# A change to a kernel

A Trainium2 kernel in raw Bass. Each change is traced through the code before it is run; then its result is given, and at the end why.

## The inputs

From the reference program:

~~~python
kernel_name = 'mk_flamingo_gated_d1_seqx_r8_0f966a'
~~~

The reference program's inputs, by name, type and shape:

~~~text
x: float32 [8, 256, 128]
ctx_1024: float32 [8, 64, 128]
g_xattn: float32 [1]
g_ffn: float32 [1]
L0_xattn_Wq: float32 [128, 128]
L0_xattn_Wkv: float32 [128, 256]
L0_xattn_Wout: float32 [128, 128]
L0_xattn_bout: float32 [128]
L0_ffn_Wg: float32 [128, 8]
L0_ffn_bg: float32 [8]
L0_ffn_W1: float32 [8, 128, 512]
L0_ffn_W2: float32 [8, 128, 512]
L0_ffn_W3: float32 [8, 512, 128]
~~~

## The kernel

This version passes the check below. Parts that the changes do not touch are left out, as marked.

~~~python
import concourse.bass as bass
from concourse import mybir
from contextlib import ExitStack
def flamingo_gated_block(nc, x, ctx, g_xattn, g_ffn, wq, wk, wv, wout, bout, wg, bg, w1, w2, w3,
                         slots_dram, answers_dram, out):
    fp32, bf16 = mybir.dt.float32, mybir.dt.bfloat16
    i32, u32 = mybir.dt.int32, mybir.dt.uint32
    ALU = mybir.AluOpType
    ACT = mybir.ActivationFunctionType
    AX = mybir.AxisListType
    B, N, D = x.shape
    M = ctx.shape[1]
    HEADS, HD = 16, 8
    PAIRS = HEADS // 2
    UP = 4
    UNITS = 2 * B
    KEYS = M + N
    T = B * N
    TILES = T // 128
    GROUPS = ((0, 1), (1, 1), (2, 2), (4, 2), (6, 2))
    GROUP_OF = [g for g, (_, n) in enumerate(GROUPS) for _ in range(n)]
    STORES = B // 2
    E, _, H = w1.shape
# ... lines 24 to 35 left out
    VB = 18
    VBLKS = 3 * PAIRS * 2
    VW = 32
    C_ID, C_IDX, C_W, C_MEAN, C_RSTD = D, D + 1, D + 3, D + 5, D + 7
    ROW = D + 8
# ... lines 41 to 45 left out
    with es:
        def sb(name, shape, dt=fp32):
            return es.enter_context(nc.sbuf_tensor(name, shape, dt))
        def sem(name):
            return es.enter_context(nc.semaphore(name))
        PS = es.enter_context(nc.psum_tensor("PS", [128, 8, 512], fp32))
        xs = sb("xs", [128, TILES, ROW])
        kst = sb("kst", [128, B * PAIRS * KEYS], bf16)
        qst = sb("qst", [128, B * PAIRS * N], bf16)
        pt = sb("pt", [128, 2, 2 * UP, 512])
        vp = sb("vp", [128, B * VBLKS * VB + VW])
        kp = sb("kp", [128, 3, B, KEYS], bf16)
        qp = sb("qp", [128, 3, B, N], bf16)
# ... lines 59 to 65 stand in the diff
        mean = sb("mean", [128, 128])
        bg2 = sb("bg2", [128, 2, E])
        gx = sb("gx", [128, 1])
        gf = sb("gf", [128, 1])
        tgx = sb("tgx", [128, 1])
        tgf = sb("tgf", [128, 1])
        ident = sb("ident", [128, 128])
# ... lines 73 to 83 left out
        veps = sb("veps", [128, TILES])
        rstd = sb("rstd", [128, TILES])
        veps2 = sb("veps2", [128, 2, 2])
        mx = sb("mx", [128, 2, 2, 2 * UP])
        mxb = sb("mxb", [128, 2, 2, 2, 2, UP], bf16)
        mrow = sb("mrow", [128, 2, N], bf16)
# ... lines 90 to 95 stand in the diff
        lab = sb("lab", [128, 2, 2, E], bf16)
        run = sb("run", [128, 2, E], bf16)
        run1 = sb("run1", [128, E], bf16)
# ... lines 99 to 106 left out
        pace = sb("pace", [128, 4])
        wt = sb("wt", [128, 2, 3, ST_TILES])
        ptf = pt[:, 1, :, :].rearrange("p b c -> p (b c)")
        hcat = ptf[:, 0:B * KEYS].rearrange("p (b k) -> p b k", k=KEYS)
        o = B * KEYS
        xn = [ptf[:, o + 2 * D * i:o + 2 * D * i + 2 * D].rearrange("p (t d) -> p t d", d=D) for i in range(2)]
        o += 4 * D
        ctxs = ptf[:, o:o + 4 * D].rearrange("p (t d) -> p t d", d=D)
        rq = [work[:, N * i:N * i + N] for i in range(3)]
        rk = [work[:, 3 * N + KEYS * i:3 * N + KEYS * i + KEYS] for i in range(3)]
# ... lines 117 to 123 stand in the diff
        def keys_of(r, g):
            b0, n = GROUPS[g]
            return kst[r, b0 * PAIRS * KEYS:(b0 + n) * PAIRS * KEYS].rearrange("p (g b k) -> p g b k", g=PAIRS, b=n)
# ... lines 127 to 159 left out
        small_in = sem("small_in")
        zeros_set = sem("zeros_set")
        vp_zeroed = sem("vp_zeroed")
        vp_set = sem("vp_set")
        fixed_set = sem("fixed_set")
        consts = sem("consts")
        cast = sem("cast")
        bias_scaled = sem("bias_scaled")
# ... lines 168 to 171 left out
        rstd_ready = sem("rstd_ready")
# ... lines 173 to 179 left out
        v_ready = sem("v_ready")
# ... lines 181 to 188 left out
        v_done = sem("v_done")
        stack_in = [sem(f"stack_in{g}") for g in range(len(GROUPS))]
# ... lines 191 to 200 left out
        ot_done = sem("ot_done")
        oT_ready = sem("oT_ready")
        rec_done = sem("rec_done")
        att_done = sem("att_done")
        attT_ready = sem("attT_ready")
        attT_done = sem("attT_done")
        y_ready = sem("y_ready")
        x1_done = sem("x1_done")
# ... lines 209 to 217 stand in the diff
        e01_done = sem("e01_done")
        pos_ready = sem("pos_ready")
        wts_done = sem("wts_done")
        dest_ready = sem("dest_ready")
        halfway = sem("halfway")
# ... lines 223 to 225 left out
        ex_in = [sem(f"ex_in{e}") for e in range(E)]
# ... lines 227 to 235 left out
        added = sem("added")
        stored = sem("stored")
# ... lines 238 to 244 stand in the diff
        AT_MAX = -2 * SL + 2
        AT_SPLIT = -SL
        AT_MT = -SL + 3
        AT_MROW = -SL + 4
# ... lines 249 to 255 left out
        AT_NORM = 2 * SL + 4
        AT_ATTT = 2 * SL + 6
        AT_ATTC = 2 * SL + 8
        AT_PROJ = 2 * SL + 10
# ... lines 260 to 279 stand in the diff
        def batch_due(tick, slot, at, late_at=None):
            U = due(tick, slot, at)
            if U in EVERY and U % 2 and (late_at is None or U // 2 < LATE):
                return U // 2
            if late_at is not None:
                U = due(tick, slot, late_at)
                if U in EVERY and U % 2 and U // 2 >= LATE:
                    return U // 2
# ... lines 288 to 297 stand in the diff
            bank = (7, 0, 1)[s] if e == E - 1 else 6 + e % 2
            return PS[0:n, bank, 128 * s:128 * s + D]
        def positions_at(b):
            return POS_LATE if b >= LATE else POS
# ... lines 302 to 336 left out
        def _(sp):
            def load_tokens(g):
                b0, n = GROUPS[g]
                sp.dma_start(xs[:, 2 * b0:2 * (b0 + n), 0:D], x_tiles(x)[:, 2 * b0:2 * (b0 + n), :]).then_inc(x_in[g], 16)
            load_tokens(0)
# ... lines 342 to 353 stand in the diff
            load_parts(sp, load_k, KPART, 0, (0,))
            load_parts(sp, load_q, QPART, 0, (1,))
            load_parts(sp, load_k, KPART, 0, (1,))
            load_parts(sp, load_q, QPART, 0, (2,))
# ... lines 358 to 361 left out
            def load_maxima(U):
                gp, i, g0 = place(U)
                sp.wait_ge(mrow_done, U + 1)
                sp.dma_start(queries_of(slice(FIXED, 128, 4 * RPD), gp)[:, g0:g0 + UP, i, :],
                             mrow[0:4 * UP, U % 2, :]).then_inc(m_in[U % 2], 16)
            def load_expert(e):
                if e >= 2:
                    sp.wait_ge(h_ready, HC * (e - 1))
                sp.dma_start(w1s[:, e % 2, :], w1[e]).then_inc(wx_in[e % 2], 16)
                sp.dma_start(w2s[:, e % 2, :], w2[e]).then_inc(wx_in[e % 2], 16)
                if e >= 2:
                    sp.wait_ge(yo_ready, ST_TILES * (e - 1))
                sp.dma_start(w3s[:, e % 2, :, :], w3[e].rearrange("(c p) d -> p c d", p=128)
                             ).then_inc(w3_in[e % 2], 16)
            def store_tokens(g):
                sp.wait_ge(x1_done, 2 * g + 2)
                sp.dma_start(x_tiles(out)[:, 4 * g:4 * g + 4, :], xs[:, 4 * g:4 * g + 4, 0:D]).then_inc(stored, 16)
# ... lines 379 to 399 left out
            for i in range(2):
                sp.wait_ge(sent[i], 16 * 4 * B // 2)
            sp.wait_ge(st_ready, UP * UNITS)
# ... lines 403 to 411 left out
            sp.wait_ge(stored, 16 * STORES)
            sp.wait_ge(added, 16 * ST_TILES * E)
        @block.gpsimd
        def _(pool):
            nc.gpsimd.memset(ident[:, :], 0.0).then_inc(consts, 1)
            pool.wait_ge(consts, 1)
# ... lines 418 to 423 stand in the diff
                b0, n = GROUPS[g]
                t0, t1 = 2 * b0, 2 * (b0 + n)
                pool.wait_ge(stat, 2 * t1)
                nc.gpsimd.tensor_scalar(veps[:, t0:t1], mv[:, t0:t1, 1], 1.0, EPS, ALU.mult, ALU.add
                                        ).then_inc(eps_added, 1)
                pool.wait_ge(eps_added, g + 1)
                nc.gpsimd.tensor_tensor(rstd[:, t0:t1], veps[:, t0:t1], half[:, 0:t1 - t0], ALU.pow
                                        ).then_inc(rstd_ready, 1)
            def third_parts(b):
                pool.wait_ge(q2_done, b + 1)
                nc.gpsimd.tensor_tensor(qp[:, 2, b, :], rq[b % 3], qp[:, 1, b, :], ALU.subtract).then_inc(q3_done, 1)
                pool.wait_ge(k2_done, b + 1)
                nc.gpsimd.tensor_tensor(kp[:, 2, b, :], rk[b % 3], kp[:, 1, b, :], ALU.subtract).then_inc(k3_done, 1)
            rstd_of(0)
            nc.gpsimd.memset(maskb[:, :], 0.0).then_inc(consts, 1)
            nc.gpsimd.memset(ones[:, :], 1.0).then_inc(consts, 1)
            nc.gpsimd.memset(halves[:, :, :], 0.0).then_inc(consts, 1)
            nc.gpsimd.memset(blank[:, :, :], 0.0).then_inc(consts, 1)
            rstd_of(1)
            pool.wait_ge(consts, 7)
            for i, p0 in enumerate((0, 64)):
                if i:
                    pool.wait_ge(consts, 9)
                mv_, hv = maskb[p0:p0 + 64, :], halves[p0:p0 + 64, :, :]
                nc.gpsimd.affine_select(out=mv_, in_=mv_, compare_op=ALU.is_ge, fill=MASKED, base=0,
                                        pattern=[[-1, 128]], channel_multiplier=1).then_inc(consts, 1)
                nc.gpsimd.affine_select(out=hv, in_=hv, compare_op=ALU.not_equal, fill=1.0, base=0,
                                        pattern=[[64, 2], [-1, 128]], channel_multiplier=1).then_inc(consts, 1)
            pool.wait_ge(consts, 11)
# ... lines 453 to 458 left out
            pool.wait_ge(vp_set, 4)
            rstd_of(2)
# ... lines 461 to 466 stand in the diff
                                    pattern=[[1, 128]], channel_multiplier=-1).then_inc(consts, 1)
            nc.gpsimd.iota(iotak[:, :, :], pattern=[[0, 4], [1, E]], base=0, channel_multiplier=0,
# ... lines 469 to 478 stand in the diff
                if b == 0:
                    pool.wait_ge(bias_scaled, 1)
                    pool.wait_ge(xn_ready, B)
                bv = bb[:, :]
# ... lines 483 to 486 left out
            def clear_slots(n):
                if n == 0:
                    pool.wait_ge(consts, N_CONSTS)
                nc.gpsimd.dma_start(slots.rearrange("(p n) c -> p n c", p=128)[:, CLEAR * n:CLEAR * n + CLEAR, :],
                                    blank[:, :, :]).then_inc(dram_zero, 16)
            def select(U, i):
                pool.wait_ge(exp_done, UP * U + UP // 2 * (i + 1))
                v = pt[:, U % 2, UP * i:UP * i + UP, :]
                last = v[:, :, 0:128].rearrange("p h (c q) -> p h c q", c=2)
                nc.gpsimd.affine_select(out=last, in_=last, compare_op=ALU.is_ge, fill=0.0, base=64,
                                        pattern=[[0, UP], [0, 2], [1, 64]], channel_multiplier=-1).then_inc(sel_done, 1)
                mid = v[:, :, 320:448]
                nc.gpsimd.affine_select(out=mid, in_=mid, compare_op=ALU.is_ge, fill=0.0, base=0,
                                        pattern=[[0, UP], [1, 128]], channel_multiplier=-1).then_inc(sel_done, 1)
            def norm_batch(b):
# ... lines 502 to 504 left out
                pool.wait_ge(eps_added, len(GROUPS) + b + 1)
                nc.gpsimd.tensor_tensor(beside(b, C_RSTD, 1)[:, :, 0], veps2[:, b % 2, :], half[:, 0:2], ALU.pow
                                        ).then_inc(rstd_ready, 1)
            def send_rows(b, n):
                k, t = n // 2, n % 2
                if n == 0:
                    if b == 0:
                        pool.wait_ge(dram_zero, 16 * (SLOTS // 128 // CLEAR))
                    pool.wait_ge(dest_ready, b + 1)
                    pool.wait_ge(rstd_ready, len(GROUPS) + b + 1)
                nc.gpsimd.indirect_dma_start(
                    out=slots, out_offset=bass.IndirectOffsetOnAxis(
                        ap=dest[:, b % 2, 2 * t + k:2 * t + k + 1], axis=0),
                    in_=xs[:, 2 * b + t, :], in_offset=None,
                    bounds_check=SLOTS - 1, oob_is_err=False).then_inc(sent[b % 2], 16)
            for tick in range(-1, UNITS + 7):
                for slot in range(SL):
# ... lines 522 to 526 left out
                        if (U := due(tick, slot, AT_SEL[i])) in EVERY:
                            select(U, i)
# ... lines 529 to 540 stand in the diff
                    pool.wait_ge(stored, 16 * STORES)
                else:
                    pool.wait_ge(added, 16 * ST_TILES * e)
                for s in range(ST_TILES):
                    pool.wait_ge(yr_done, ST_TILES * e + s + 1)
                    n = 128 if s < ST_TILES - 1 else LAST
                    nc.gpsimd.indirect_dma_start(
# ... lines 548 to 550 left out
                        bounds_check=T - 1, oob_is_err=False, compute_op=ALU.add).then_inc(added, 16)
        @block.scalar
        def _(act):
# ... lines 554 to 556 left out
            act.dma_start(xs[:, 4:8, 0:D], x_tiles(x)[:, 4:8, :]).then_inc(x_in[2], 16)
# ... lines 558 to 565 left out
            nc.scalar.copy(hcat[:, :, 0:M], PS[:, 7, :].rearrange("p (b m) -> p b m", m=M)).then_inc(ctxT_done, 1)
            def tokens_turned(b):
                act.wait_ge(tr_ready, b + 1)
                nc.scalar.copy(hcat[:, b, M:KEYS], PS[:, b % 2, 0:N]).then_inc(hT_ready, 1)
            tokens_turned(0)
            tokens_turned(1)
            for b in range(B):
                act.wait_ge(q_ready, b + 1)
                nc.scalar.copy(qp[:, 0, b, :], PS[:, 2 + b % 2, 0:N]).then_inc(q1_done, 1)
                act.wait_ge(k_ready, b + 1)
                nc.scalar.copy(kp[:, 0, b, :], PS[:, 4 + b % 2, 0:KEYS]).then_inc(k1_done, 1)
                act.wait_ge(rq_done, b + 1)
                nc.scalar.copy(qp[:, 1, b, :], rq[b % 3]).then_inc(q2_done, 1)
                act.wait_ge(v_ready, b + 1)
# ... lines 580 to 582 left out
                nc.scalar.copy(vplaces(0, 128, b, 0, 2), v[:, 0:256].rearrange("p (g q d) -> p g q d", q=2, d=HD))
                nc.scalar.copy(vplaces(64, 128, b, 2, 1),
                               PS[64:128, 6 + b % 2, 256:384].rearrange("p (g q d) -> p g q d", q=2, d=HD)
# ... lines 586 to 592 stand in the diff
                act.wait_ge(mT_ready, U + 1)
                if U >= 2:
                    act.wait_ge(m_in[U % 2], 16 * (U // 2))
                nc.scalar.copy(mrow[0:4 * UP, U % 2, :], MT[0:4 * UP, :]).then_inc(mrow_done, 1)
            def exponentials(U, p):
                if p == 0 and U >= 2:
                    act.wait_ge(pv_done, U - 1)
                act.wait_ge(st_ready, UP * U + p + 1)
                nc.scalar.activation(pt[:, U % 2, 2 * p:2 * p + 2, :], PS[:, 4:6, :], ACT.Exp, scale=SCALE
                                     ).then_inc(exp_done, 1)
            def values_out(V):
                act.wait_ge(pv_done, V + 1)
                if V == 0:
                    act.wait_ge(q3_done, B)
# ... lines 607 to 621 stand in the diff
                        if (U := due(tick, slot, AT_EXP + 4 * p)) in EVERY:
# ... lines 623 to 634 stand in the diff
                        if b == B - 1:
                            nc.scalar.activation(gate[:, 0, 0:1], tgf[:, :], ACT.Silu)
            def tokens_in(e):
# ... lines 638 to 640 left out
                nc.scalar.copy(xT[:, e % 2, :], PS[:, e % 2, 0:CAP]).then_inc(xT_done, 1)
            tokens_in(0)
            for e in range(E):
                for c in range(HC):
# ... lines 645 to 650 left out
                    nc.scalar.activation(gate[:, n % 2, :], PS[:, 2 + n % 2, 0:CAP], ACT.Silu).then_inc(gate_done, 1)
        @block.vector
        def _(dve):
            nc.vector.memset(zeros[:, :], 0.0).then_inc(zeros_set, 1)
            nc.vector.memset(vp[:, 0:B // 2 * VBLKS * VB], 0.0).then_inc(vp_zeroed, 1)
# ... lines 656 to 666 left out
            def norm_tokens(b):
                dve.wait_ge(rstd_ready, GROUP_OF[b] + 1)
# ... lines 669 to 689 left out
            stats_of(0)
            stats_of(1)
# ... lines 692 to 697 stand in the diff
            for b in range(B):
                parts(b)
                if b + 3 < B:
                    norm_tokens(b + 3)
# ... lines 702 to 707 stand in the diff
                a = 2 * (n % 2)
                nc.vector.tensor_reduce(mx[:, U % 2, 0, 2 * p:2 * p + 2], PS[:, a:a + 2, 0:192], axis=AX.X, op=ALU.max)
                nc.vector.tensor_reduce(mx[:, U % 2, 1, 2 * p:2 * p + 2], PS[:, a:a + 2, 192:512], axis=AX.X,
                                        op=ALU.max).then_inc(max_done, 1)
            def split_maxima(U, step):
                m = mx[:, U % 2, :, :].rearrange("p t (g q) -> p t q g", q=2)
                if step == 0:
                    dve.wait_ge(max_done, UP * (U + 1))
# ... lines 716 to 718 left out
                if step == 1:
                    dve.wait_ge(split_done, 2 * U + 1)
                    nc.vector.tensor_tensor(mxb[:, U % 2, :, :, 1, :], m, mxb[:, U % 2, :, :, 0, :], ALU.subtract
# ... lines 722 to 728 stand in the diff
                if b >= 2 and V % 2 == 0:
                    dve.wait_ge(attT_ready, b - 1)
                for t in range(2):
# ... lines 732 to 738 stand in the diff
            def tokens_norm(b, step):
                base = S_STAT + 4 * b
                if step == 0:
                    dve.wait_ge(y_ready, b + 1)
                    if b == 0:
# ... lines 744 to 751 stand in the diff
                        nc.vector.bn_stats(stats[:, i, :], xs[:, 2 * b + i, 0:D]).then_inc(stat, 1)
                if step == 2:
                    for i in range(2):
                        dve.wait_ge(stat, base + i + 1)
                        nc.vector.bn_aggr(xs[:, 2 * b + i, C_MEAN:C_MEAN + 2], stats[:, i, :]).then_inc(stat, 1)
# ... lines 757 to 766 stand in the diff
                if step == 1:
                    dve.wait_ge(route, r + 1)
                    for t in range(2):
                        c = nc.vector.max(top[:, t, :], lg[:, t, :])
                    c.then_inc(route, 1)
                if step == 2:
                    dve.wait_ge(route, r + 2)
                    for t in range(2):
                        c = nc.vector.max_index(topi[:, t, :], top[:, t, :], lg[:, t, :])
                    c.then_inc(route, 1)
                    nc.vector.tensor_tensor(d01[:, :], top[:, :, 1], top[:, :, 0], ALU.subtract).then_inc(d01_ready, 1)
                if step == 3:
                    dve.wait_ge(route, r + 3)
                    nc.vector.tensor_copy(beside(b, C_IDX, TOPK), topi[:, :, 0:TOPK]).then_inc(route, 1)
                if step == 4:
                    if b == 0:
                        dve.wait_ge(consts, N_CONSTS)
                    dve.wait_ge(route, r + 4)
                    iv = beside(b, C_IDX, TOPK)
                    nc.vector.tensor_tensor(oh[:, :, :].rearrange("p (t k) e -> p t k e", k=TOPK),
# ... lines 787 to 789 left out
                                            ALU.is_equal).then_inc(route, 1)
                if step == 5:
                    dve.wait_ge(route, r + 5)
# ... lines 793 to 807 left out
            def destinations(b, step):
                wr = S_WTS * b
                if step == 0:
                    dve.wait_ge(e01_done, b + 1)
                    nc.vector.tensor_scalar(s01[:, :], e01[:, :], 1.0, None, ALU.add).then_inc(wts_done, 1)
                if step == 1:
                    dve.wait_ge(wts_done, wr + 1)
                    nc.vector.reciprocal(beside(b, C_W, 1)[:, :, 0], s01[:, :]).then_inc(wts_done, 1)
                    dve.wait_ge(pos_ready, b + 1)
                    pv = positions_at(b)
                    nc.vector.tensor_tensor(ohp[:, :, :].rearrange("p (t k) e -> p t k e", k=TOPK),
# ... lines 819 to 821 left out
                                            ALU.mult).then_inc(wts_done, 1)
                if step == 2:
                    dve.wait_ge(wts_done, wr + 3)
                    nc.vector.tensor_tensor(beside(b, C_W + 1, 1)[:, :, 0], beside(b, C_W, 1)[:, :, 0], e01[:, :], ALU.mult)
                    nc.vector.tensor_reduce(posk[:, :], ohp[:, :, :], axis=AX.X, op=ALU.add).then_inc(wts_done, 1)
                if step == 3:
                    dve.wait_ge(wts_done, wr + 4)
                    nc.vector.tensor_scalar(over[:, :], posk[:, :], float(CAP), float(NEVER), ALU.is_gt, ALU.mult)
                    nc.vector.scalar_tensor_tensor(slotf[:, :].rearrange("p (t k) -> p t k", k=TOPK),
                                                   beside(b, C_IDX, TOPK), float(CAP),
                                                   posk[:, :].rearrange("p (t k) -> p t k", k=TOPK), ALU.mult, ALU.add
                                                   ).then_inc(wts_done, 1)
                if step == 4:
                    dve.wait_ge(wts_done, wr + 5)
                    if b >= 2:
                        dve.wait_ge(sent[b % 2], 16 * 4 * (b // 2))
                    nc.vector.scalar_tensor_tensor(dest[:, b % 2, :], slotf[:, :], -1.0, over[:, :], ALU.add, ALU.add
                                                   ).then_inc(dest_ready, 1)
# ... lines 840 to 847 stand in the diff
                    for p in range(UP):
                        if (U := due(tick, slot, AT_MAX + 4 * p)) in EVERY:
# ... lines 850 to 865 left out
            def gated(e, c):
                n = HC * e + c
                dve.wait_ge(gate_done, n + 1)
                nc.vector.tensor_tensor(hid[:, e % 2, c, :], PS[:, 4 + n % 2, 0:CAP], gate[:, n % 2, :],
                                        ALU.mult).then_inc(hid_done, 1)
# ... lines 871 to 917 left out
        def _(pe):
            def transpose(src, n, bank):
                for i in range(n):
                    c = nc.tensor.transpose(PS[:, bank, 128 * i:128 * i + 128], src[:, i, :], ident[:, :])
                return c
# ... lines 923 to 927 left out
            pe.wait_ge(consts, 2)
            pe.wait_ge(ctx_in, 16)
# ... lines 930 to 935 stand in the diff
                pe.wait_ge(hT_ready, b + 1)
                if b >= 2:
                    pe.wait_ge(rq_done, b - 1)
                nc.tensor.matmul(PS[:, 2 + b % 2, 0:N], wqs[:, :], hcat[:, b, M:KEYS], start=True, stop=True
                                 ).then_inc(q_ready, 1)
                if b >= 2:
# ... lines 942 to 952 stand in the diff
            def keep_active(bank, n):
                ov = ones[:, :]
# ... lines 955 to 990 left out
                c.then_inc(s_ready, 1)
            def scores_t(U, p):
# ... lines 993 to 999 stand in the diff
                    pe.wait_ge(exp_done, n)
                for k0, (c0, c1, q0) in zip((0, 128, 192), PT_COLS):
# ... lines 1002 to 1006 left out
            def values(V, step):
                b, g0 = V // 2, UP * (V % 2)
                if step == 0:
                    pe.wait_ge(sel_done, 4 * (V + 1))
                    if V >= 1:
                        pe.wait_ge(ot_done, V)
                    pe.wait_ge(mrow_done, min(V + 3, UNITS))
                chunk = step // 2
                c0, c1, q0 = PT_COLS[chunk]
# ... lines 1016 to 1022 left out
            def maxima_t(U):
                pe.wait_ge(split_done, 2 * (U + 1))
                if U == 0:
                    pe.wait_ge(v_done, B)
                if U >= 1:
                    pe.wait_ge(mrow_done, U)
                if U >= 3:
                    pe.wait_ge(ot_done, U - 2)
# ... lines 1031 to 1036 left out
            def turn_values(V):
                pe.wait_ge(ot_done, V + 1)
                if V >= 1:
# ... lines 1040 to 1052 stand in the diff
                for t in range(2):
                    c = nc.tensor.transpose(MISC[:, 128 * t:128 * t + 128], att[:, b % 2, t, :], ident[:, :])
# ... lines 1055 to 1085 stand in the diff
                    pe.wait_ge(max_done, UP * UNITS)
                pos = positions_at(b)
                cur, rn = lab[:, b % 2, :, :], run[:, b % 2, :]
# ... lines 1089 to 1092 left out
                nc.tensor.matmul(pos[:, 1, :], ones[:, :], rn, start=False, stop=True).then_inc(pos_ready, 1)
            pe.wait_ge(consts, 11)
# ... lines 1095 to 1109 stand in the diff
                        if (U := due(tick, slot, AT_S1 + 4 * p)) in EVERY:
                            scores(U, p)
# ... lines 1112 to 1117 stand in the diff
                            pe.wait_ge(max_done, UP * UNITS)
                        keep_active(1, 2)
# ... lines 1120 to 1124 left out
                    if (V := due(tick, slot, AT_OT)) in EVERY:
                        turn_values(V)
                    if (b := batch_due(tick, slot, AT_ATTT)) in BATCHES:
# ... lines 1128 to 1137 stand in the diff
            for n in range(4):
                pe.wait_ge(halfway, n + 1)
# ... lines 1140 to 1221 left out
~~~

## The check

Each version is built for the chip and then run in the instruction-level simulator with its race detector on. The run must end, and the outputs must be finite and agree with the reference within bounds. A version can fail by a data race, a semaphore race, a deadlock, NaN or inf, wrong values, a read of memory that it has not written, or a refusal by the build. The simulator fills memory that was never written with NaN and refuses most reads of bytes that still belong to an earlier tile.

## Change 1, to the kernel above

~~~diff
--- before.py
+++ after.py
@@ -59,7 +59,7 @@
         wqs = sb("wqs", [128, D])
         wks = sb("wks", [128, D])
         wvs = sb("wvs", [128, D])
-        wos = sb("wos", [128, D])
+        wos = sb("wos", [128, D + E])
         bb = sb("bb", [128, D])
         wgs = sb("wgs", [128, E])
         wgc = sb("wgc", [128, E])
@@ -90,6 +90,9 @@
         work = sb("work", [128, 3 * (N + KEYS)])
         rec = sb("rec", [128, 2, UP, 2])
         lg = sb("lg", [128, 2, E])
+        lg0 = sb("lg0", [128, 2, E])
+        xg = sb("xg", [128, TILES, E])
+        std = sb("std", [128, TILES])
         top = sb("top", [128, 2, 8])
         topi = sb("topi", [128, 2, 8], u32)
         oh = sb("oh", [128, 4, E])
@@ -117,7 +120,7 @@
         att = work[:, 0:4 * D].rearrange("p (a t d) -> p a t d", a=2, t=2)
         ots = work[:, 2 * N:4 * N].rearrange("p (a n) -> p a n", a=2)
         attT = work[:, 4 * N:5 * N]
-        h2t = work[:, 5 * N:6 * N]
+        wT = ptf[:, B * KEYS + 4 * D:B * KEYS + 6 * D]
         slots = bass.AP(tensor=answers_dram.tensor, offset=answers_dram.offset, ap=[[ROW, SLOTS], [1, ROW]])
         def beside(b, c, n):
             return xs[:, 2 * b:2 * b + 2, c:c + n]
@@ -209,9 +212,14 @@
         tanh_done = sem("tanh_done")
         wg_mean = sem("wg_mean")
         wgc_done = sem("wgc_done")
-        h2T_ready = sem("h2T_ready")
-        h2T_done = sem("h2T_done")
-        lg_ready = sem("lg_ready")
+        mean_set = sem("mean_set")
+        wg_in = sem("wg_in")
+        std_ready = sem("std_ready")
+        xg_done = sem("xg_done")
+        wT_ready = sem("wT_ready")
+        wT_done = sem("wT_done")
+        wgp_ready = sem("wgp_ready")
+        wgp_done = sem("wgp_done")
         route = sem("route")
         lab_ready = sem("lab_ready")
         d01_ready = sem("d01_ready")
@@ -238,7 +246,7 @@
         S_ROUTE = 7
         S_WTS = 5
         S_STAT = 2 * TILES
-        N_CONSTS = 16
+        N_CONSTS = 15
         EVERY, BATCHES = range(UNITS), range(B)
         SL = 16
         AT_S1 = -2 * SL
@@ -260,20 +268,17 @@
         AT_X1 = 2 * SL + 12
         AT_STAT = (2 * SL + 13, 2 * SL + 15)
         AT_RSTD = 2 * SL + 15
-        AT_H2T = 3 * SL + 6
-        AT_H2C = 3 * SL + 8
-        AT_LG = 3 * SL + 10
-        AT_TOP = (3 * SL + 12, 3 * SL + 13, 3 * SL + 15, 4 * SL, 4 * SL + 1, 4 * SL + 3, 4 * SL + 5, 4 * SL + 6)
-        AT_E01 = 4 * SL + 4
-        AT_POS = 4 * SL + 13
-        AT_DEST = (4 * SL + 8, 4 * SL + 15, 5 * SL, 5 * SL + 1, 5 * SL + 2)
-        AT_SENT = (5 * SL + 8, 5 * SL + 10, 5 * SL + 16, 5 * SL + 18)
+        AT_TOP = (3 * SL + 2, 3 * SL + 3, 3 * SL + 5, 3 * SL + 6, 3 * SL + 7, 3 * SL + 9, 3 * SL + 11, 3 * SL + 12)
+        AT_E01 = 3 * SL + 6
+        AT_POS = 3 * SL + 10
+        AT_DEST = (3 * SL + 8, 3 * SL + 13, 3 * SL + 14, 3 * SL + 15, 4 * SL)
+        AT_SENT = (4 * SL + 8, 4 * SL + 10, 4 * SL + 16, 4 * SL + 18)
         LATE = B - 2
-        LATE_TOP = tuple(3 * SL + 12 + i // 2 for i in range(8))
-        LATE_E01 = 3 * SL + 14
-        LATE_POS = 3 * SL + 15
-        LATE_DEST = (3 * SL + 15, 4 * SL, 4 * SL + 1, 4 * SL + 1, 4 * SL + 2)
-        LATE_SENT = ((4 * SL + 3, 4 * SL + 4, 4 * SL + 20, 4 * SL + 21), (4 * SL + 3, 4 * SL + 4, 4 * SL + 5, 4 * SL + 6))
+        LATE_TOP = tuple(3 * SL + i // 2 for i in range(8))
+        LATE_E01 = 3 * SL + 2
+        LATE_POS = 3 * SL + 3
+        LATE_DEST = (3 * SL + 3, 3 * SL + 4, 3 * SL + 5, 3 * SL + 5, 3 * SL + 6)
+        LATE_SENT = tuple(3 * SL + 7 + i for i in range(4))
         def due(tick, slot, at):
             n = SL * tick + slot - at
             return n // SL if n % SL == 0 else None
@@ -288,10 +293,14 @@
             return None
         O = PS[:, 6, 0:N]
         MT = PS[:, 6, N:2 * N]
-        OT = PS[:, 7, 0:N].rearrange("p (t j c) -> p t j c", t=2, j=UP)
         MISC = PS[:, 7, N:2 * N]
-        LOGITS = PS[:, 7, 0:2 * E].rearrange("p (t e) -> p t e", e=E)
-        POS = PS[:, 7, 2 * E:4 * E].rearrange("p (t e) -> p t e", e=E)
+        PROJ0 = 2 * N - 2 * (D + E)
+        PROJ = PS[:, 7, PROJ0:2 * N].rearrange("p (t c) -> p t c", t=2)
+        POS = PS[:, 7, 0:2 * E].rearrange("p (t e) -> p t e", e=E)
+        OROWS = VW * (UP - 1) + VB
+        def turned(t, c, dims):
+            v = PS[:, 7, OROWS * t + c:OROWS * t + c + 1]
+            return bass.AP(tensor=v.tensor, offset=v.offset, ap=[v.ap[0], *dims])
         POS_LATE = PS[:, 0, 0:2 * E].rearrange("p (t e) -> p t e", e=E)
         PT_COLS = ((64, 320, 0), (320, 512, 64), (0, 64, 192))
         def answers(e, s, n):
@@ -342,12 +351,13 @@
             for w, s in ((wq, wqs), (wk, wks)):
                 sp.dma_start(s[:, :], w).then_inc(w_in, 16)
             load_tokens(1)
+            sp.dma_start(wgs[:, :], wg).then_inc(wg_in, 16)
             load_tokens(3)
             load_tokens(4)
-            for s, w in ((gx, g_xattn.partition_broadcast(128)), (gf, g_ffn.partition_broadcast(128)), (wgs, wg),
+            for s, w in ((gx[:, :], g_xattn.partition_broadcast(128)), (gf[:, :], g_ffn.partition_broadcast(128)),
                          (bg2[:, 0, :], bg.partition_broadcast(128)), (bg2[:, 1, :], bg.partition_broadcast(128)),
-                         (wos, wout), (bb, bout.partition_broadcast(128))):
-                sp.dma_start(s[:, :], w).then_inc(small_in, 16)
+                         (wos[:, 0:D], wout), (bb[:, :], bout.partition_broadcast(128))):
+                sp.dma_start(s, w).then_inc(small_in, 16)
             sp.wait_ge(fixed_set, 2)
             sp.wait_ge(zeros_set, 1)
             load_parts(sp, load_q, QPART, 0, (0,))
@@ -418,6 +428,7 @@
             nc.gpsimd.affine_select(out=ident[:, :], in_=ident[:, :], compare_op=ALU.not_equal, fill=1.0, base=0,
                                     pattern=[[-1, 128]], channel_multiplier=1).then_inc(consts, 1)
             nc.gpsimd.memset(half[:, :], -0.5).then_inc(consts, 1)
+            nc.gpsimd.memset(mean[:, :], 1.0 / D).then_inc(mean_set, 1)
             nc.gpsimd.memset(qst[:, 0:PAIRS * N].bitcast(fp32), 0.0).then_inc(fixed_set, 1)
             nc.gpsimd.memset(kst[:, 0:PAIRS * KEYS], -1.0).then_inc(fixed_set, 1)
             def rstd_of(g):
@@ -461,6 +472,8 @@
             third_parts(0)
             rstd_of(3)
             rstd_of(4)
+            pool.wait_ge(rstd_ready, len(GROUPS))
+            nc.gpsimd.tensor_tensor(std[:, :], veps[:, :], rstd[:, :], ALU.mult).then_inc(std_ready, 1)
             for b in range(1, B):
                 third_parts(b)
             nc.gpsimd.affine_select(out=tri[:, :], in_=ones[:, :], compare_op=ALU.is_ge, fill=0.0, base=0,
@@ -469,10 +482,9 @@
                            allow_small_or_imprecise_dtypes=True).then_inc(consts, 1)
             nc.gpsimd.iota(xs[:, :, C_ID:C_ID + 1].bitcast(i32), pattern=[[128, TILES], [0, 1]], base=0,
                            channel_multiplier=1).then_inc(consts, 1)
-            nc.gpsimd.memset(mean[:, :], 1.0 / D).then_inc(consts, 1)
             nc.gpsimd.iota(blank[:, :, D:D + 1].bitcast(i32), pattern=[[0, CLEAR], [0, 1]], base=NEVER,
                            channel_multiplier=0).then_inc(consts, 1)
-            pool.wait_ge(small_in, 16 * 7)
+            pool.wait_ge(small_in, 16 * 6)
             pool.wait_ge(tanh_done, 1)
             nc.gpsimd.tensor_scalar(bb[:, :], bb[:, :], tgx[:, 0:1], None, ALU.mult).then_inc(bias_scaled, 1)
             def add_bias(b):
@@ -529,12 +541,10 @@
                     if (b := batch_due(tick, slot, AT_RSTD)) in BATCHES:
                         norm_batch(b)
                     for n in range(4):
-                        for late in LATE_SENT:
-                            b = batch_due(tick, slot, AT_SENT[n], late[n])
-                            if b in BATCHES and LATE_SENT[max(b - LATE, 0)] is late:
-                                send_rows(b, n)
-                                if b == B - 1:
-                                    nc.gpsimd.memset(pace[:, n:n + 1], 0.0).then_inc(halfway, 1)
+                        if (b := batch_due(tick, slot, AT_SENT[n], LATE_SENT[n])) in BATCHES:
+                            send_rows(b, n)
+                            if b == B - 1:
+                                nc.gpsimd.memset(pace[:, n:n + 1], 0.0).then_inc(halfway, 1)
             tokens = out.rearrange("b n d -> (b n) d")
             for e in range(E):
                 if e == 0:
@@ -586,7 +596,7 @@
                                ).then_inc(v_done, 1)
                 if b + 2 < B:
                     tokens_turned(b + 2)
-            act.wait_ge(small_in, 16 * 7)
+            act.wait_ge(small_in, 16 * 6)
             nc.scalar.activation(tgx[:, :], gx[:, :], ACT.Tanh)
             nc.scalar.activation(tgf[:, :], gf[:, :], ACT.Tanh).then_inc(tanh_done, 1)
             def maxima_row(U):
@@ -607,15 +617,12 @@
                     act.wait_ge(k3_done, B)
                 if V >= 2:
                     act.wait_ge(oT_ready, V - 1)
-                nc.scalar.copy(ots[:, V % 2, :], O).then_inc(ot_done, 1)
+                nc.scalar.copy(ots[0:OROWS, V % 2, :], PS[0:OROWS, 6, 0:N]).then_inc(ot_done, 1)
             def attention_out(b):
                 act.wait_ge(attT_ready, b + 1)
                 if b >= 1:
                     act.wait_ge(y_ready, b)
                 nc.scalar.copy(attT, MISC).then_inc(attT_done, 1)
-            def tokens_turned_again(b):
-                act.wait_ge(h2T_ready, b + 1)
-                nc.scalar.copy(h2t, MISC).then_inc(h2T_done, 1)
             for tick in range(-1, UNITS + 7):
                 for slot in range(SL):
                     for p in range(UP):
@@ -623,12 +630,13 @@
                             exponentials(U, p)
                     if (U := due(tick, slot, AT_MROW)) in EVERY:
                         maxima_row(U)
+                    if tick == -1 and slot == 11:
+                        act.wait_ge(wT_ready, 1)
+                        nc.scalar.copy(wT, PS[:, 5, 0:2 * D]).then_inc(wT_done, 1)
                     if (U := due(tick, slot, AT_OTS)) in EVERY:
                         values_out(U)
                     if (b := batch_due(tick, slot, AT_ATTC)) in BATCHES:
                         attention_out(b)
-                    if (b := batch_due(tick, slot, AT_H2C)) in BATCHES:
-                        tokens_turned_again(b)
                     if (b := batch_due(tick, slot, AT_E01, LATE_E01)) in BATCHES:
                         act.wait_ge(d01_ready, b + 1)
                         nc.scalar.activation(e01[:, :], d01[:, :], ACT.Exp).then_inc(e01_done, 1)
@@ -692,6 +700,8 @@
             norm_tokens(0)
             norm_tokens(1)
             stats_of(2)
+            dve.wait_ge(wg_mean, 1)
+            nc.vector.tensor_tensor(wgc[:, :], wgs[:, :], PS[:, 6, 3 * D:3 * D + E], ALU.subtract).then_inc(wgc_done, 1)
             norm_tokens(2)
             nc.vector.tensor_copy(identb[:, :], ident[:, :])
             nc.vector.memset(run[:, 0, :], 0.0).then_inc(cast, 1)
@@ -702,6 +712,12 @@
                 second_part(b)
                 if b < 2:
                     stats_of(3 + b)
+            dve.wait_ge(std_ready, 1)
+            dve.wait_ge(v_ready, B)
+            sv = std[:, :]
+            nc.vector.tensor_tensor(xg[:, :, :], PS[:, 7, 3 * D:4 * D].rearrange("p (t e) -> p t e", e=E),
+                                    bass.AP(tensor=sv.tensor, offset=sv.offset, ap=[sv.ap[0], [1, TILES], [0, E]]),
+                                    ALU.mult).then_inc(xg_done, 1)
             def maxima(U, p):
                 n = UP * U + p
                 dve.wait_ge(s_ready, n + 1)
@@ -722,7 +738,7 @@
                                             ).then_inc(split_done, 1)
             def invert(V):
                 dve.wait_ge(oT_ready, V + 1)
-                nc.vector.reciprocal(rec[:, :, :, :], OT[:, :, :, HD:2 * HD + 2:HD + 1]).then_inc(rec_done, 1)
+                nc.vector.reciprocal(rec[:, :, :, :], turned(0, HD, ([OROWS, 2], [VW, UP], [HD + 1, 2]))).then_inc(rec_done, 1)
             def normalize(V):
                 b, g0 = V // 2, UP * (V % 2)
                 dve.wait_ge(rec_done, V + 1)
@@ -732,7 +748,7 @@
                     rv = rec[:, t, :, :]
                     c = nc.vector.tensor_tensor(
                         att[:, b % 2, t, 2 * HD * g0:2 * HD * (g0 + UP)].rearrange("p (j q d) -> p j q d", q=2, d=HD),
-                        OT[:, t, :, 0:2 * HD + 2].rearrange("p j (q d) -> p j q d", q=2)[:, :, :, 0:HD],
+                        turned(t, 0, ([VW, UP], [HD + 1, 2], [1, HD])),
                         bass.AP(tensor=rv.tensor, offset=rv.offset, ap=[rv.ap[0], [2, UP], [1, 2], [0, HD]]),
                         ALU.mult)
                 c.then_inc(att_done, 1)
@@ -744,8 +760,11 @@
                         dve.wait_ge(tanh_done, 1)
                     dve.wait_ge(bias_added, b + 1)
                     v = beside(b, 0, D)
-                    nc.vector.scalar_tensor_tensor(v, MISC.rearrange("p (t d) -> p t d", t=2), tgx[:, 0:1], v,
-                                                   ALU.mult, ALU.add).then_inc(x1_done, 1)
+                    nc.vector.scalar_tensor_tensor(v, PROJ[:, :, 0:D], tgx[:, 0:1], v, ALU.mult, ALU.add)
+                    if b == 0:
+                        dve.wait_ge(wgp_done, 1)
+                    nc.vector.scalar_tensor_tensor(lg0[:, :, :], PROJ[:, :, D:D + E], tgx[:, 0:1],
+                                                   xg[:, 2 * b:2 * b + 2, :], ALU.mult, ALU.add).then_inc(x1_done, 1)
                 if step == 1:
                     dve.wait_ge(x1_done, b + 1)
                     for i in range(2):
@@ -757,10 +776,10 @@
             def top_two(b, step):
                 r = S_ROUTE * b
                 if step == 0:
-                    dve.wait_ge(lg_ready, b + 1)
+                    dve.wait_ge(x1_done, b + 1)
                     dve.wait_ge(rstd_ready, len(GROUPS) + b + 1)
                     for t in range(2):
-                        c = nc.vector.scalar_tensor_tensor(lg[:, t, :], LOGITS[:, t, :],
+                        c = nc.vector.scalar_tensor_tensor(lg[:, t, :], lg0[:, t, :],
                                                            xs[:, 2 * b + t, C_RSTD:C_RSTD + 1], bg2[:, t, :],
                                                            ALU.mult, ALU.add)
                     c.then_inc(route, 1)
@@ -840,8 +859,13 @@
             for tick in range(-2, UNITS + 7):
                 for slot in range(SL):
                     if tick == -1 and slot == 13:
-                        dve.wait_ge(wg_mean, 1)
-                        nc.vector.tensor_tensor(wgc[:, :], wgs[:, :], PS[:, 5, 0:E], ALU.subtract).then_inc(wgc_done, 1)
+                        dve.wait_ge(wgp_ready, 1)
+                        nc.vector.tensor_copy(wos[:, D:D + E], PS[:, 5, 2 * D:2 * D + E])
+                        dve.wait_ge(xg_done, 1)
+                        bv = PS[:, 5, 2 * D + E:2 * D + 2 * E]
+                        nc.vector.tensor_tensor(xg[:, :, :], xg[:, :, :],
+                                                bass.AP(tensor=bv.tensor, offset=bv.offset,
+                                                        ap=[bv.ap[0], [0, TILES], [1, E]]), ALU.add).then_inc(wgp_done, 1)
                     for step in range(2):
                         if (U := due(tick, slot, AT_SPLIT + step)) in EVERY:
                             split_maxima(U, step)
@@ -930,6 +954,9 @@
             transpose(ctxs, 4, 7).then_inc(ctxT_ready, 1)
             turn_tokens_in(0)
             turn_tokens_in(1)
+            pe.wait_ge(mean_set, 1)
+            pe.wait_ge(wg_in, 16)
+            nc.tensor.matmul(PS[:, 6, 3 * D:3 * D + E], mean[:, :], wgs[:, :], start=True, stop=True).then_inc(wg_mean, 1)
             pe.wait_ge(w_in, 48)
             pe.wait_ge(ctxT_done, 1)
             for b in range(B):
@@ -942,11 +969,18 @@
                     pe.wait_ge(rk_done, b - 1)
                 nc.tensor.matmul(PS[:, 4 + b % 2, 0:KEYS], wks[:, :], hcat[:, b, :], start=True, stop=True
                                  ).then_inc(k_ready, 1)
+                if b == 0:
+                    pe.wait_ge(wgc_done, 1)
                 if b >= 2:
                     pe.wait_ge(v_done, b - 1)
                 for i, k0 in enumerate((0, 128, 192)):
                     c = nc.tensor.matmul(PS[:, 6 + b % 2, 128 * i:128 * i + 128], hcat[:, b, k0:k0 + 128], wvs[:, :],
                                          start=True, stop=True)
+                if b % 2:
+                    for i in range(4):
+                        tok = hcat[:, b - 1 + i // 2, M + 128 * (i % 2):M + 128 * (i % 2) + 128]
+                        c0 = 3 * D + 2 * E * (b - 1) + E * i
+                        c = nc.tensor.matmul(PS[:, 7, c0:c0 + E], tok, wgc[:, :], start=True, stop=True)
                 c.then_inc(v_ready, 1)
                 if b + 2 < B:
                     turn_tokens_in(b + 2)
@@ -993,7 +1027,7 @@
                 gp, i, g0 = place(U)
                 if p == 0:
                     if U == 0:
-                        pe.wait_ge(wgc_done, 1)
+                        pe.wait_ge(wgp_done, 1)
                     pe.wait_ge(m_in[U % 2], 16 * (U // 2 + 1))
                 n = UP * U + p
                 if n >= 1:
@@ -1040,13 +1074,11 @@
                     pe.wait_ge(att_done, V)
                 if V % 2 == 0 and V >= 2:
                     pe.wait_ge(x1_done, V // 2)
-                if V % 2 == 0 and V >= 4:
-                    pe.wait_ge(wts_done, S_WTS * (V // 2 - 2) + 3)
-                if V % 2 and V >= 3:
-                    pe.wait_ge(route, S_ROUTE * ((V - 3) // 2) + 1)
+                if V % 2 and V >= 3 and (V - 3) // 2 < LATE:
+                    pe.wait_ge(wts_done, S_WTS * ((V - 3) // 2) + 3)
                 for t in range(2):
-                    c = nc.tensor.transpose(PS[:, 7, 128 * t:128 * t + 128], ots[:, V % 2, 128 * t:128 * t + 128],
-                                            ident[:, :])
+                    c = nc.tensor.transpose(PS[:, 7, OROWS * t:OROWS * t + OROWS],
+                                            ots[0:OROWS, V % 2, 128 * t:128 * t + 128], ident[0:OROWS, 0:OROWS])
                 c.then_inc(oT_ready, 1)
             def turn_attention(b):
                 pe.wait_ge(att_done, 2 * b + 2)
@@ -1055,31 +1087,17 @@
                 c.then_inc(attT_ready, 1)
             def project(b):
                 pe.wait_ge(attT_done, b + 1)
-                if b == 0:
-                    pe.wait_ge(small_in, 16 * 7)
                 for t in range(2):
-                    c = nc.tensor.matmul(MISC[:, 128 * t:128 * t + 128], attT[:, 128 * t:128 * t + 128], wos[:, :],
+                    c = nc.tensor.matmul(PROJ[:, t, :], attT[:, 128 * t:128 * t + 128], wos[:, :],
                                          start=True, stop=True)
                 c.then_inc(y_ready, 1)
-            def turn_tokens(b):
-                pe.wait_ge(x1_done, b + 1)
-                pe.wait_ge(att_done, min(2 * b + 3, UNITS))
-                for t in range(2):
-                    c = nc.tensor.transpose(MISC[:, 128 * t:128 * t + 128], xs[:, 2 * b + t, 0:D], ident[:, :])
-                c.then_inc(h2T_ready, 1)
-            def logits(b):
-                pe.wait_ge(h2T_done, b + 1)
-                for t in range(2):
-                    c = nc.tensor.matmul(LOGITS[:, t, :], h2t[:, 128 * t:128 * t + 128], wgc[:, :],
-                                         start=True, stop=True)
-                c.then_inc(lg_ready, 1)
             def positions(b):
                 if b == 0:
                     pe.wait_ge(consts, N_CONSTS)
                 pe.wait_ge(lab_ready, b + 1)
                 pe.wait_ge(route, S_ROUTE * b)
                 if b < LATE:
-                    pe.wait_ge(x1_done, b + 2)
+                    pe.wait_ge(att_done, 2 * b + 3)
                 elif b > LATE:
                     pe.wait_ge(wts_done, S_WTS * (b - 1) + 3)
                 else:
@@ -1095,15 +1113,24 @@
             pe.wait_ge(cast, 1)
             pe.wait_ge(fixed_set, 2)
             pe.wait_ge(rq_done, B)
-            def gate_means():
-                pe.wait_ge(consts, N_CONSTS)
-                pe.wait_ge(small_in, 16 * 7)
+            def turn_weights():
+                pe.wait_ge(small_in, 16 * 6)
+                pe.wait_ge(bias_scaled, 1)
                 pe.wait_ge(rk_done, B)
-                nc.tensor.matmul(PS[:, 5, 0:E], mean[:, :], wgs[:, :], start=True, stop=True).then_inc(wg_mean, 1)
+                nc.tensor.transpose(PS[:, 5, 0:D], wos[:, 0:D], ident[:, :])
+                nc.tensor.transpose(PS[:, 5, D:2 * D], bb[:, :], ident[:, :]).then_inc(wT_ready, 1)
+            def project_gate():
+                pe.wait_ge(wT_done, 1)
+                for i in range(2):
+                    c = nc.tensor.matmul(PS[:, 5, 2 * D + E * i:2 * D + E * i + E], wT[:, D * i:D * i + D], wgc[:, :],
+                                         start=True, stop=True)
+                c.then_inc(wgp_ready, 1)
             for tick in range(-2, UNITS + 7):
                 for slot in range(SL):
                     if tick == -1 and slot == 10:
-                        gate_means()
+                        turn_weights()
+                    if tick == -1 and slot == 12:
+                        project_gate()
                     for p in range(UP):
                         if (U := due(tick, slot, AT_S2 + 4 * p)) in EVERY:
                             scores_t(U, p)
@@ -1112,6 +1139,7 @@
                     if tick <= 1 and slot % 4 == 0:
                         if tick == -2 and slot == 0:
                             pe.wait_ge(v_done, B)
+                            pe.wait_ge(xg_done, 1)
                         keep_active(7, 2 if tick <= 0 else 1)
                     if UNITS - 2 <= tick <= UNITS + 2 and slot % 4 == 0:
                         if tick == UNITS - 2 and slot == 0:
@@ -1128,10 +1156,6 @@
                         turn_attention(b)
                     if (b := batch_due(tick, slot, AT_PROJ)) in BATCHES:
                         project(b)
-                    if (b := batch_due(tick, slot, AT_H2T)) in BATCHES:
-                        turn_tokens(b)
-                    if (b := batch_due(tick, slot, AT_LG)) in BATCHES:
-                        logits(b)
                     if (b := batch_due(tick, slot, AT_POS, LATE_POS)) in BATCHES:
                         positions(b)
             keep_active(1, 8)
~~~

### Trace

1. Hunks in order.
- `wos` grows to D+E columns. New `lg0`, `xg`, `std`.
- `h2t` goes; `wT` is carved from `pt[:,1]`.
- Semaphores `h2T_*` and `lg_ready` go; `mean_set`, `wg_in`, `std_ready`, `xg_done`, `wT_*`, `wgp_*` come. `N_CONSTS` 16 to 15.
- Schedule: routing moves about a tick earlier.
- Bank 7 is redrawn: `PROJ`, `POS`, packed transposes of OROWS columns.
- SP: `wgs` moves to `wg_in`; `small_in` has six DMAs.
- Pool: early `mean` memset, `std`, single `LATE_SENT`.
- ACT: 114-row `ots` copy, `wT` copy, second token turn gone.
- DVE: `wgc` early from bank 6, `xg` from bank 7, gate projection from bank 5, `lg0` beside x1.
- PE: early `wg_mean`, `xg` matmuls, `turn_weights`, `project_gate`; `turn_tokens` and `logits` removed.

2. Sizes. `PS[:, 7, :]` split by `(b m)` has 512 columns, and `hcat` chunks at 0, 128, 192 with N=256 give KEYS=320, M=64, B=8. B * N is 2048, so TILES=16; D=128, and `PS[:, 7, 3 * D:4 * D]` viewed as 16 by E gives E=8. OROWS=32*3+18=114; two turns fill columns 0..227. PROJ0=512-272=240, so `PROJ` is 240..511. They do not overlap.

3. Constants. ident 2, half 1, four memsets make 7, four selects make 11, then tri, iotak, xs ids, blank make 15. `small_in`: gx, gf, two bg, wos, bb make 6; all three waits say `16 * 6`. Both counts agree.

4. Algebra. `wgc` is wg minus its column mean, so its columns sum to zero. `xn @ wgc` times std, where std = veps * veps^-0.5, equals x @ wgc. `wT` holds wos transposed and bb transposed; as lhsT they give wos@wgc and bb@wgc, the latter equal on all partitions. `bb` is already scaled: `pe.wait_ge(bias_scaled, 1)`. Then lg0 = tgx*(att@wos@wgc) + x@wgc + bb@wgc, which is x1@wgc. Times rstd plus bg: the old logits. Only rounding differs.

5. `xg` columns: b=1, i=0 gives 384; b=7, i=3 gives 384+96+24=504..511. Column index is E*(2(b-1)+i), the tile number, matching `xg[:, 2 * b:2 * b + 2, :]`. The token slice at M+128*(i%2) ends at 320. `start=True` clears bits only, as the Trainium skill's PSUM page says, and every group here is one matmul, so nothing is lost.

6. Early `wgc`. Can PE and DVE block each other? DVE runs `norm_tokens(0)`, `(1)`, `stats_of(2)`, then waits `wg_mean`. PE issues that matmul after `turn_tokens_in(1)`, which needs only those two batches, plus `mean_set` and `wg_in`. No cycle. DVE reads bank 6; PE's first V write there waits `pe.wait_ge(wgc_done, 1)` at b=0. Closed.

7. `std`. Pool waits `rstd_ready` 5 from its own five calls. Stats for the last group come at b=1 of the DVE loop, and Pool's earlier `third_parts(0)` needs only batch 0's second parts. `veps` is not rewritten; later batches use `veps2`. No cycle.

8. `xg` read in bank 7. DVE waits `v_ready` 8, not `v_done` 8. ACT, released by that same increment, copies columns 0..383 of bank 7. Are the two ordered? Nothing printed orders them. Both only read, and different columns, so no byte is written. PE's next bank-7 write, `keep_active(7, ...)`, waits `v_done` and `xg_done`, so write against read is covered. The Trainium skill's PSUM page warns that a ScalarE read beside a VectorE read of one bank and quadrant also raises a collision on silicon. This is therefore a real hazard on the chip; whether the detector reports two reads as a conflict is not shown. It stays open as the main risk.

9. Bank 5. `turn_weights` waits `rk_done` B, so the K reads there are over. Transposes fill 0..255; ACT copies after `wT_ready`; PE writes 256..271 after `wT_done`; DVE reads after `wgp_ready`; `scores_t(0,0)` waits `wgp_done`. Slots 10, 11, 12, 13 of tick -1. `AT_S2` is not printed; the old code also put the producer at slot 10 and the release at slot 13, but a `scores_t(0,0)` at slot 11 or 12 would now block. `AT_MROW` at slot 4 with a DMA behind it makes a start that early unlikely; the line is unseen and is not counted as a fault.

10. `wT` bytes: 2560+512=3072..3327 of 4096, on the front half of `ctxs`. PE finished reading `ctxs` before `ctxT_ready`, which ACT saw before its bank-7 copy. The next writer is `exponentials(1, ...)`, on ACT after `st_ready`, and PE queues `scores_t` behind `wgp_done`. Closed.

11. `wos[:, D:D + E]` is written by DVE before `wgp_done`; `project` follows `scores_t(0,0)` on PE, which waited it. `small_in` is covered by `turn_weights`. Output is 136 columns in one bank. Closed.

12. Bank 7 in steady state, batch b. Attention turn waits `att_done` 2b+2; ACT copies MISC; `project` waits `attT_done`; DVE reads PROJ; `turn_values(2b+2)` waits `x1_done` b+1. `positions(b)` waits `att_done` 2b+3, overwriting consumed columns. `turn_values(2b+3)` waits `wts_done` 5b+3, which is the `ohp` multiply that reads POS. V=13 checks b=5; V=15 gives 6, not below LATE=6, and b=6, 7 use bank 0. Every write waits for the last read.

13. Does `positions(b)` deadlock? PE tick 2b+4 slot 10 waits `lab_ready`, issued by DVE no later than top step 7, slot 12. DVE between needs `s_ready` from slot 8 at the latest. `destinations` step 1 at slot 13 waits `pos_ready`. No cycle. Late: tops at 0..3, POS at 3, destinations 3..6, sends 7..10. Batch 5 sends at tick 16 slots 0 and 2, batch 6 at slots 7 to 10. `dest` reuse waits `sent`. The last is tick 18, below 23.

14. `turned` views: 114+8+96+9=227 is the last index, within the written range. `[HD + 1, 2]` picks columns 8 and 17, as the old stride did. The transpose of 114 rows uses a 114 by 114 identity, giving [128, 114]. DVE operands have at most one PSUM tensor each.

15. `lg0` is single: `top_two(b)` reads it at tick 2b+4, its step 1 on the same engine waits `route` r + 1, which the last of those reads raises, before the x1 of b+1 writes at tick 2b+5, and `x1_done` orders the read after the write. SBUF growth is under 700 bytes; the total cannot be formed.

16. Weighing: counts, algebra and waits all close. The riskiest new access is the DVE read of bank 7 for `xg` beside ACT's V copies; its writes are fenced by `pe.wait_ge(xg_done, 1)` and `v_ready`, and only a read-against-read overlap remains. A pass is the more likely outcome, with a reported bank conflict next.

Verdict before the run: it passes the check (chance of passing: 66 in 100).

### Result

The version failed with a data race.

~~~text
PsumBankConflict: PSUM bank conflict (core 0): Activation READ(PS) and the earlier DVE READ(PS) both use PSUM bank 7, partitions 0-31, and nothing orders them: the earlier instruction is DVE instruction #78 and engine Activation is only synchronized with DVE instructions through #75.
Prior Instruction I-1409 : DVE TensorTensor wait:S[v_ready]>=8 out=[dt.float32@xg_set:[[128, 128], [1, 128]]] in=[dt.float32@PS_set+3968:[[4096, 128], [1, 128]], dt.float32@std_set:[[16, 128], [1, 16], [0, 8]]] op=AluOpType.mult  update:S[xg_done]++1
Current Instruction I-855 : ACT TensorCopy wait:S[v_ready]>=8 out=[dt.float32@vp_set+6048:[[6944, 128], [36, 16], [27, 2], [1, 8]]] in=[dt.float32@PS_set+3584:[[4096, 128], [1, 256]]] 
~~~

## Trying a fix

Step 8 found this fault: the DVE read I-1409 for `xg` and the Activation copy I-855 both wait only `v_ready` >= 8 and share PSUM bank 7, partitions 0-31. A repair can place DVE's read after ACT's last V copies, which `v_done` counts.

~~~diff
--- before.py
+++ after.py
@@ -714,5 +714,5 @@
                     stats_of(3 + b)
             dve.wait_ge(std_ready, 1)
-            dve.wait_ge(v_ready, B)
+            dve.wait_ge(v_done, B)
             sv = std[:, :]
             nc.vector.tensor_tensor(xg[:, :, :], PS[:, 7, 3 * D:4 * D].rearrange("p (t e) -> p t e", e=E),
~~~

`v_done` reaches B only after ACT's last V copies, and those follow `v_ready`, so the wait still covers PE's matmuls into bank 7. ACT's V loop waits on no `xg_done`, and DVE has issued its `parts` by then, so no cycle shows. The left-out lines of ACT's loop could hold another dependence, though PE already waits `v_done` B at tick -2. A second hidden fault in the redrawn banks is the larger risk. Chance of passing: 80 in 100.

The patched version passed the check.

The run confirms that the conflict is gone and that the check meets no later fault behind it; the patched version was not run on a chip. The patch cures the fault: DVE's read now follows ACT's last V copies. It gives up the overlap of those reads. Another place to mend may be ACT's side, with a wait on `xg_done` before the copies of batch 7; DVE reaches its read only after `second_part` of batch 7, whose lines are left out, so a cycle there is not excluded, and no run tested it.

## Why change 1 failed

The deciding rule is in the Trainium skill's PSUM page: two engines must be kept apart by bank and 32-partition quadrant, two reads at disjoint columns included. Before the change the printed lines gave DVE no read of bank 7 beside the V copies: its reads there waited on `oT_ready`, `y_ready`, `lg_ready` or `pos_ready`, which PE raises only after it has waited for `v_done` of all batches.

The same page records a ScalarE read beside a VectorE read raising `PSUM_COLLISION`, with mostly wrong data for the colliding readers. On a chip the change could therefore do harm; whether these two reads overlap there was not run.

The trace in hindsight. Step 8 found the exact pair and the page's collision warning, then left it open with "whether the detector reports two reads as a conflict is not shown". Step 16 demoted it to "only a read-against-read overlap remains" and forecast a pass. The check lists data races, and the page's collision rule includes reads against reads, so the two waits on `v_ready` were enough to expect a failure. Step 16's "waits all close" contradicts step 8.

Step 9 reasoned that a score step due at slot 11 or 12 "would now block". Issue order decides there: within a slot, PE runs `turn_weights` and `project_gate` before `scores_t`, so one due at slot 12 would still follow `project_gate`; at slot 11 it would come first. Step 10's "bytes" are fp32 elements of `ptf`; the overlap it works out is right.

To carry over. When a change puts a second result in an occupied PSUM bank, check that the accesses of different engines to the same quadrant of it are ordered with each other, not only with the matmul; two unordered reads by different engines conflict there even at disjoint columns.
